# A change to a kernel

A Trainium2 kernel in raw Bass. Each change is traced through the code before it is run; then its result is given, and at the end why.

## The inputs

From the reference program:

~~~python
kernel_name = 'mk_xattn_ffn_d1_seqx_r4_2a9f97'
~~~

The reference program's inputs, by name, type and shape:

~~~text
x: float32 [4, 512, 512]
ctx_512: float32 [4, 512, 128]
L0_xattn_Wq: float32 [128, 128]
L0_xattn_Wk: float32 [128, 128]
L0_xattn_gamma_raw: float32 []
L0_ffn_router_w: float32 [8, 512]
L0_ffn_gate_w: float32 [8, 512, 352]
L0_ffn_up_w: float32 [8, 512, 352]
L0_ffn_down_w: float32 [8, 352, 512]
L0_ffn_s_gate_w: float32 [512, 704]
L0_ffn_s_gate_b: float32 [704]
L0_ffn_s_up_w: float32 [512, 704]
L0_ffn_s_up_b: float32 [704]
L0_ffn_s_down_w: float32 [704, 512]
L0_ffn_s_down_b: float32 [512]
~~~

## The kernel

This version passes the check below. Parts that the changes do not touch are left out, as marked.

~~~python
from contextlib import ExitStack
import concourse.bass as bass
from concourse import mybir
F32 = mybir.dt.float32
F16 = mybir.dt.float16
I32 = mybir.dt.int32
U32 = mybir.dt.uint32
ALU = mybir.AluOpType
ACT = mybir.ActivationFunctionType
AX = mybir.AxisListType
P = 128
NB, S, D = 4, 512, 512
TB = S // P
NT = NB * TB
T = NB * S
C = 128
KD = D // P
E, TOPK = 8, 2
I = 352
SI = 704
HEADS = 4
EPS = 1e-5
KTH = int(S * 0.3)
WIN = 8
PROBES = 5
ACT_TILES = 2
START_Z, SPAN_Z = 0.507, 1.5
XS, WS, HS = 16.0, 64.0, 4.0
XW = XS * WS
HW = HS * WS
DOWN_ROWS = [0, 128, I - P]
DOWN_ZERO = [0, 0, 2 * P - (I - P)]
SH_ROWS = [0, 128, 256, 384, 512, SI - P]
SH_ZERO = [0, 0, 0, 0, 0, 5 * P - (SI - P)]
DC, SC = len(DOWN_ROWS), len(SH_ROWS)
GU = 2 * I
GU_HI, GU_LO = 0, KD * GU
DN_HI, DN_LO = 2 * KD * GU, 2 * KD * GU + DC * D
EW = DN_LO + DC * D
SH = (E - 2) * EW
SG_HI, SG_LO = SH, SH + KD * 2 * SI
SD_HI, SD_LO = SH + 2 * KD * 2 * SI, SH + 2 * KD * 2 * SI + SC * D
BLOCKS = T * TOPK // P + E - 1
HEAD_BLOCKS = 3
RING = 8
TABLE_AT = [(0, 10), (10, 21), (21, 2 * NT)]
DUMMY = T
def weight_units():
    units = []
    for c in range(KD):
        for n, w in enumerate(("s_gate", "s_up")):
            units.append(([(w, None, c * P, SI)], SG_HI + (2 * c + n) * SI, SG_LO + (2 * c + n) * SI, SI, 0))
    for q in range(SC):
        units.append(([("s_down", None, SH_ROWS[q], D)], SD_HI + q * D, SD_LO + q * D, D, SH_ZERO[q]))
    for e in range(E):
        b = e * EW
        for c in range(KD):
            units.append(([("gate", e, c * P, I), ("up", e, c * P, I)], b + GU_HI + c * GU, b + GU_LO + c * GU, GU, 0))
        for q in range(DC):
            units.append(([("down", e, DOWN_ROWS[q], D)], b + DN_HI + q * D, b + DN_LO + q * D, D, DOWN_ZERO[q]))
    return units
UNITS = weight_units()
EARLY = 2 * KD
PER_EXPERT = KD + DC
LATE = EARLY + SC + (E - 2) * PER_EXPERT
LAST = LATE + PER_EXPERT
UNITS_AT = [SC + 10, 12, 10, 10]
assert EARLY + sum(UNITS_AT) == LATE
BY_POOL = LAST - EARLY
def stage_counts():
    at, early, out = [0, 0], [0] * 4, []
    for n, (src, *_) in enumerate(UNITS):
        if n < EARLY:
            early[n % 4] += 16 * len(src)
            out.append(early[n % 4])
        else:
            at[n % 2] += 16 * len(src)
            out.append(at[n % 2])
    return out
STAGED = stage_counts()
def build(nc, x, ctx_in, wq, wk, gamma, router, gate, up, down, s_gate, s_gate_b, s_up, s_up_b, s_down, s_down_b,
          out, xn_dram):
    es = ExitStack()
    def sb(name, shape, dt=F32):
        return es.enter_context(nc.sbuf_tensor(name, shape, dt))
    def sem(name):
        return es.enter_context(nc.semaphore(name))
    dram = {"gate": gate, "up": up, "down": down, "s_gate": s_gate, "s_up": s_up, "s_down": s_down}
    W = sb("W", [P, E * EW], F16)
    sim = sb("sim", [P, TB, S])
# ... lines 91 to 93 left out
    xb = sb("xb", [P, TB, D])
    xn = sb("xn", [P, 2, 2 * D], F16)
    ysh = sb("ysh", [P, 2, D])
# ... lines 97 to 99 left out
    stage = sb("stage", [P, 2, SI])
    below = sb("below", [P, S])
    sdb = sb("sdb", [P, 2, D], F16)
    ident = sb("ident", [P, P])
# ... lines 104 to 110 left out
    gam = sb("gam", [P, 4])
# ... lines 112 to 136 left out
    early = hS[:, :, :, :].rearrange("p s c t -> p (s c t)").bitcast(F32)[:, 0:4 * SI].rearrange("p (a n) -> p a n", a=4)
# ... lines 138 to 143 left out
    def rv(at, n):
        return rt[:, at:at + n]
# ... lines 146 to 181 left out
    bank = [es.enter_context(nc.psum_tensor(f"bank{i}", [P, 512], F32)) for i in range(8)]
# ... lines 183 to 191 left out
    d_stage = [sem(f"d_stage{i}") for i in range(2)]
# ... lines 193 to 201 left out
    s_rw = sem("s_rw")
    s_gam = sem("s_gam")
    s_cT = sem("s_cT")
    s_cTc = sem("s_cTc")
# ... lines 206 to 210 left out
    s_x1 = sem("s_x1")
# ... lines 212 to 217 left out
    s_xT = sem("s_xT")
    s_lg = sem("s_lg")
    s_lgc = sem("s_lgc")
# ... lines 221 to 224 left out
    s_hlo = sem("s_hlo")
    s_yps = sem("s_yps")
    s_y = sem("s_y")
    s_whi = sem("s_whi")
    s_wlo = sem("s_wlo")
    s_wloD = sem("s_wloD")
    s_cnt = sem("s_cnt")
# ... lines 232 to 255 left out
    N_CONST = 12
    @block.sync
    def _(sp):
        sp.dma_start(below[:, 0:C], wq).then_inc(d_w, 16)
        sp.dma_start(below[:, C:2 * C], wk).then_inc(d_w, 16)
        sp.dma_start(kT[:, :].rearrange("p (t c) -> p t c", t=TB), ctx_in[0].rearrange("(t p) c -> p t c", p=P)).then_inc(d_ctx, 16)
        def load_early(n):
            if n >= 4:
                sp.wait_ge(s_wloD, n - 3)
            (name, e, row, cols), = UNITS[n][0]
            sp.dma_start(early[:, n % 4, 0:cols], dram[name][row:row + P, :]).then_inc(d_early[n % 4], 16)
        for n in range(4):
            load_early(n)
        sp.dma_start(gam[:, 0:1], gamma.to_broadcast([P, 1])).then_inc(d_in, 16)
        sp.dma_start(ysh[0:E, 0, :], router).then_inc(d_in, 16)
        sp.dma_start(ysh[0:1, 1, :], s_down_b).then_inc(d_in, 16)
        for n, v in enumerate((s_gate_b, s_up_b)):
            for q in range(SC):
                sp.dma_start(bias[:, n, q:q + 1], v[SH_ROWS[q]:SH_ROWS[q] + P, :]).then_inc(d_in, 16)
        sp.dma_start(xb[:, :, :], x[0].rearrange("(t p) d -> p t d", p=P)).then_inc(d_x, 16)
        for n in range(4, EARLY):
            load_early(n)
        sp.wait_ge(s_zero, 1)
        sp.dma_start(xn_dram[DUMMY:DUMMY + P, :], xn[:, 0, :]).then_inc(d_zero, 16)
        sp.dma_start(out[DUMMY:DUMMY + P, :], ylast[:, 0, :]).then_inc(d_zero, 16)
        for b in range(NB):
            if b + 1 < NB:
                sp.wait_ge(s_sim, TB * (b + 1))
                sp.dma_start(kT[:, :].rearrange("p (t c) -> p t c", t=TB), ctx_in[b + 1].rearrange("(t p) c -> p t c", p=P)).then_inc(d_ctx, 16)
            for t in range(TB):
                g = TB * b + t
                sp.wait_ge(s_x1, g + 1)
                sp.dma_start(out[g * P:(g + 1) * P, :], xb[:, t, :]).then_inc(d_x1, 16)
            for t in range(TB):
                g = TB * b + t
                sp.wait_ge(s_nlo, g + 1)
                sp.dma_start(xn_dram[g * P:(g + 1) * P, :], xn[:, t % 2, :]).then_inc(d_xn[t % 2], 16)
            if b + 1 < NB:
                sp.dma_start(xb[:, :, :], x[b + 1].rearrange("(t p) d -> p t d", p=P)).then_inc(d_x, 16)
        sp.wait_ge(d_x1, 16 * NT)
        for i in range(2):
            sp.wait_ge(d_xn[i], 16 * NT // 2)
        sp.wait_ge(d_zero, 32)
    @block.gpsimd
    def _(pool):
        chain = [0]
        def link(ins):
            chain[0] += 1
            ins.then_inc(s_pool, 1)
            pool.wait_ge(s_pool, chain[0])
# ... lines 306 to 308 left out
        pool.wait_ge(s_const, 1)
        pool.tensor_copy(ident16[:, :], ident[:, :]).then_inc(s_const, 1)
        link(pool.memset(row0[:, :], 0.0))
        pool.memset(row0[0:1, :], 1.0).then_inc(s_const, 1)
# ... lines 313 to 315 left out
        units = iter(range(EARLY, LAST))
        def split_lo(n):
            src, hi, lo, cols, zero = UNITS[n]
            st = stage[:, n % 2, 0:cols]
            pool.wait_ge(s_whi, n + 1)
            link(pool.tensor_scalar(st, st, WS, 1.0, ALU.mult, ALU.mult))
            last = pool.tensor_tensor(W[:, lo:lo + cols], st, W[:, hi:hi + cols], ALU.subtract)
            if zero:
                link(last)
                link(pool.memset(W[0:zero, hi:hi + cols], 0.0))
                last = pool.memset(W[0:zero, lo:lo + cols], 0.0)
            last.then_inc(s_wlo, 1)
        def split_some(k):
            for _ in range(k):
                split_lo(next(units))
        def power(n):
            pool.wait_ge(s_var, n + 1)
            pool.tensor_tensor(rstd[:, :], pw[:, 0, :], pw[:, 1, :], ALU.pow).then_inc(s_rstd, 1)
        def add_shared(b, t, src):
            g = TB * b + t
            pool.wait_ge(s_y, g + 1)
            pool.wait_ge(d_x1, 16 * TB * (b + 1))
            pool.dma_start(out[g * P:(g + 1) * P, :], src[:, t % 2, :], accum_op=ALU.add).then_inc(d_y[t % 2], 16)
        def xn_lo(b, t):
            g = TB * b + t
            pool.wait_ge(s_nhi, g + 1)
            pool.tensor_tensor(xn[:, t % 2, D:2 * D], xb[:, t, :], xn[:, t % 2, 0:D], ALU.subtract).then_inc(s_nlo, 1)
        for b in range(NB):
            power(3 * b)
            power(3 * b + 1)
            split_some(UNITS_AT[b])
            pool.wait_ge(s_bad, b + 1)
            pool.partition_all_reduce(bad[:, 1:2], bad[:, 0:1], P, bass.bass_isa.ReduceOp.max).then_inc(s_badr, 1)
            if b:
                add_shared(b - 1, 0, ysh)
                add_shared(b - 1, 1, ysh)
            power(3 * b + 2)
            if b:
                add_shared(b - 1, 2, ysh)
            xn_lo(b, 0)
            xn_lo(b, 1)
            if b:
                add_shared(b - 1, 3, ysh)
            xn_lo(b, 2)
            xn_lo(b, 3)
        pool.wait_ge(s_A, NT)
        pool.iota(iota, [[1, P]], base=0, channel_multiplier=0, allow_small_or_imprecise_dtypes=True).then_inc(s_const, 1)
        pool.iota(io8, [[1, E]], base=0, channel_multiplier=0, allow_small_or_imprecise_dtypes=True).then_inc(s_const, 1)
        pool.iota(tok1, [[P, NT]], base=1, channel_multiplier=1, allow_small_or_imprecise_dtypes=True).then_inc(s_const, 1)
# ... lines 365 to 376 left out
        def gather(j, p):
            link2(pool.tensor_copy(gidx[:, p:p + 1], idx[:, bass.ds(j, 1)]), s_gi, j + 1)
            pool.indirect_dma_start(out=xg[p], out_offset=None, in_=xn_dram,
                                    in_offset=bass.IndirectOffsetOnAxis(ap=gidx[:, p:p + 1], axis=0)).then_inc(d_xg[p], 16)
        def scatter(j, m, p):
            if isinstance(j, int) and j == 0:
                for i in range(2):
                    pool.wait_ge(d_y[i], 16 * NT // 2)
            pool.wait_ge(s_y2, j + 1)
            if not (isinstance(j, int) and j == 0):
                pool.wait_ge(d_sc[1 - p], 16 * (m + 1) if p else 16 * m)
            link2(pool.tensor_copy(sidx[:, p:p + 1], idx[:, bass.ds(j, 1)]), s_si, j + 1)
            pool.indirect_dma_start(out=out, out_offset=bass.IndirectOffsetOnAxis(ap=sidx[:, p:p + 1], axis=0),
                                    in_=y2[:, p, :], in_offset=None, compute_op=ALU.add).then_inc(d_sc[p], 16)
        def link2(ins, s, v):
            ins.then_inc(s, 1)
            pool.wait_ge(s, v)
            pool.sem_inc(s_held, 1)
# ... lines 395 to 400 left out
        def step(j, m, p, fetch=True):
            if fetch:
                pool.wait_ge(s_x2ps, j + 1)
                gather(j + 2, p)
            if not (isinstance(j, int) and j == 0):
                scatter(j - 1, m if p else m - 1, 1 - p)
# ... lines 407 to 410 left out
    @block.scalar
    def _(act):
        loads = iter(range(EARLY, len(UNITS)))
        def load_unit(n):
            if n >= len(UNITS):
                return
            if n - 2 >= LAST:
                act.wait_ge(s_wloD, EARLY + n - 2 - LAST + 1)
            elif n - 2 >= EARLY:
                act.wait_ge(s_wlo, n - 2 - EARLY + 1)
            at = 0
            for name, e, row, cols in UNITS[n][0]:
                src = dram[name] if e is None else dram[name][e]
                act.dma_start(stage[:, n % 2, at:at + cols], src[row:row + P, :]).then_inc(d_stage[n % 2], 16)
                at += cols
        def split_hi(n):
            src, hi, lo, cols, zero = UNITS[n]
            if n == LATE:
                act.wait_ge(s_gu, NB * SC)
            if n == LAST:
                act.wait_ge(s_yps, NT)
            act.wait_ge(d_stage[n % 2], STAGED[n])
            act.activation(W[:, hi:hi + cols], stage[:, n % 2, 0:cols], ACT.Copy, scale=WS).then_inc(s_whi, 1)
            load_unit(n + 1)
        def split_some(k):
            for _ in range(k):
                split_hi(next(loads))
        load_unit(EARLY)
        act.wait_ge(s_wT, 1)
        act.activation(wqT[:, :], bank[0][:, 0:C], ACT.Copy).then_inc(s_wTc, 1)
        act.activation(wkT[:, :], bank[0][:, C:2 * C], ACT.Copy).then_inc(s_wTc, 1)
        def early_hi(n):
            src, hi, lo, cols, zero = UNITS[n]
            act.wait_ge(d_early[n % 4], STAGED[n])
            act.activation(W[:, hi:hi + cols], early[:, n % 4, 0:cols], ACT.Copy, scale=WS).then_inc(s_whi, 1)
        def small_inputs():
            act.wait_ge(s_wT, 2)
            act.activation(rwT[:, 0, :, :], bank[2][:, 0:KD * E].rearrange("p (c e) -> p c e", c=KD), ACT.Copy, scale=WS).then_inc(s_wTc, 1)
            act.wait_ge(d_in, 16 * (3 + 2 * SC))
            act.wait_ge(s_zero, 2)
            act.activation(sdb[0:1, 0, :], ysh[0:1, 1, :], ACT.Copy, scale=HW).then_inc(s_wTc, 1)
            act.activation(gam[:, 1:2], gam[:, 0:1], ACT.Sigmoid).then_inc(s_gam, 1)
        def proj(b):
            act.wait_ge(s_cT, 2 * b + 1)
            act.activation(qT[:, :], bank[0][:, :], ACT.Copy).then_inc(s_cTc, 1)
            act.wait_ge(s_cT, 2 * b + 2)
            act.activation(qT[:, :], bank[0][:, :], ACT.Copy).then_inc(s_cTc, 1)
            act.activation(kT[:, :], bank[1][:, :], ACT.Copy).then_inc(s_cTc, 1)
        def scores(b, t):
            g = TB * b + t
            act.wait_ge(s_sim, g + 1)
            if b:
                act.wait_ge(s_AT, TB * b)
                act.wait_ge(s_x1, TB * (b - 1) + t + 1)
            act.activation(sim[:, t, :], bank[t % 2][:, :], ACT.Copy).then_inc(s_simc, 1)
        def sig_scores(b, t):
            g = TB * b + t
            act.wait_ge(s_simc, g + 1)
            if g >= 2:
                act.wait_ge(s_A, g - 1)
            act.activation(sigA[:, t % 2, :], sim[:, t, :], ACT.Sigmoid, scale=1.0 / ((C / HEADS) ** 0.5 * HEADS)).then_inc(s_sigA, 1)
        def sh_sig(b, q):
            n = SC * b + q
            act.wait_ge(s_gu, n + 1)
            if n >= 2:
                act.wait_ge(s_hlo, n - 1)
            act.activation(sgt[:, q % 2, :], bank[4 + 2 * (q % 2)][:, :], ACT.Silu, bias=bias[:, 0, q:q + 1],
                           scale=1.0 / XW).then_inc(s_sg, 1)
        def sh_hi(b, q):
            n = SC * b + q
            act.wait_ge(s_t2, n + 1)
            if b and q == 0:
                act.wait_ge(s_yps, TB * b)
            act.activation(hS[:, 0, q, :], sgt[:, q % 2, :], ACT.Copy, scale=HS / XW).then_inc(s_hhi, 1)
        def xn_hi(b, t):
            g = TB * b + t
            act.wait_ge(s_xn, g + 1)
            if g >= 2:
                act.wait_ge(d_xn[t % 2], 16 * (g // 2))
                act.wait_ge(s_xnT, g - 1)
            else:
                act.wait_ge(d_zero, 32)
            act.activation(xn[:, t % 2, 0:D], xb[:, t, :], ACT.Copy).then_inc(s_nhi, 1)
        def x_T(b, t):
            g = TB * b + t
            act.wait_ge(s_xnT, g + 1)
            if b and t == 0:
                act.wait_ge(s_gu, SC * b)
            act.activation(xT[:, :, :, t * P:(t + 1) * P].rearrange("p s c t -> p (s c) t"),
                           bank[2 + t % 2][:, :].bitcast(F16).rearrange("p (c t) -> p c t", c=2 * KD), ACT.Copy).then_inc(s_xT, 1)
        def count(b, it):
            act.wait_ge(s_probe, PROBES * b + it + 1)
            for t in range(TB - ACT_TILES, TB):
                act.activation(signs[:, t - (TB - ACT_TILES), :], sim[:, t, :], ACT.Sign, bias=nprobe[:, t:t + 1],
                               accum_out=probe[:, 1, t:t + 1]).then_inc(s_cnt, 1)
        def shared_out(b, t, dst):
            g = TB * b + t
            act.wait_ge(s_yps, g + 1)
            if dst is ysh and g >= 2 or t >= 2:
                act.wait_ge(d_y[t % 2], 16 * (g // 2))
            act.activation(dst[:, t % 2, :], bank[4 + t][:, :], ACT.Copy, scale=1.0 / HW).then_inc(s_y, 1)
        proj(0)
        for t in range(TB):
            scores(0, t)
        small_inputs()
        for n in range(EARLY):
            early_hi(n)
        for b in range(NB):
            sig_scores(b, 0)
            sig_scores(b, 1)
            k = UNITS_AT[b]
            for it in range(PROBES):
                count(b, it)
                if b:
                    sh_sig(b - 1, it)
                    if it:
                        sh_hi(b - 1, it - 1)
                split_some(k // PROBES + (it < k % PROBES))
            if b:
                sh_sig(b - 1, SC - 1)
                sh_hi(b - 1, SC - 2)
                sh_hi(b - 1, SC - 1)
            if b + 1 < NB:
                proj(b + 1)
            sig_scores(b, 2)
            sig_scores(b, 3)
            if b:
                shared_out(b - 1, 0, ysh)
                shared_out(b - 1, 1, ysh)
            if b + 1 < NB:
                for t in range(TB):
                    scores(b + 1, t)
            if b:
                shared_out(b - 1, 2, ysh)
            xn_hi(b, 0)
            xn_hi(b, 1)
            x_T(b, 0)
            x_T(b, 1)
            if b:
                shared_out(b - 1, 3, ysh)
            xn_hi(b, 2)
            xn_hi(b, 3)
            x_T(b, 2)
            x_T(b, 3)
        sh_sig(NB - 1, 0)
        for q in range(SC):
            if q + 1 < SC:
                sh_sig(NB - 1, q + 1)
            if q == 0:
                act.wait_ge(s_top2, 1)
                act.activation(wt[:, 0, :], wt[:, 1, :], ACT.Sigmoid, scale=1.0 / XW).then_inc(s_wt, 1)
                act.wait_ge(s_wt, 1)
                act.activation(wt[:, 1, :], wt[:, 1, :], ACT.Sigmoid, scale=-1.0 / XW).then_inc(s_wt, 1)
            sh_hi(NB - 1, q)
        split_some(PER_EXPERT)
# ... lines 566 to 571 left out
        def routed_sig(j, p):
            act.wait_ge(s_gu2, j + 1)
            act.activation(sg2[:, p, :], bank[4 + 2 * p][:, 0:I], ACT.Silu, scale=1.0 / XW).then_inc(s_sig2, 1)
        def routed_h(j, p):
            act.wait_ge(s_h2ps, j + 1)
            if not (isinstance(j, int) and j < 2):
                act.wait_ge(s_y2ps, j - 1)
            act.activation(hT2[:, 0, :, p, :], bank[1][:, 0:DC * P].rearrange("p (c t) -> p c t", c=DC), ACT.Copy).then_inc(s_h2hi, 1)
        def routed_y(j, m, p):
            act.wait_ge(s_y2ps, j + 1)
            if not (isinstance(j, int) and j < 2):
                act.wait_ge(d_sc[p], 16 * m)
            act.activation(y2[:, p, :], bank[2 + p][:, :], ACT.Copy, scale=wcol[:, bass.ds(j, 1)]).then_inc(s_y2, 1)
        def step(j, m, p, fetch=True):
            first_block = isinstance(j, int) and j == 0
            if not first_block:
                routed_h(j - 1, 1 - p)
            routed_sig(j, p)
            if not first_block:
                routed_y(j - 1, m if p else m - 1, 1 - p)
# ... lines 592 to 597 left out
    def _(pe):
        pe.wait_ge(s_const, 1)
        pe.wait_ge(d_w, 32)
        pe.transpose(bank[0][:, 0:C], below[:, 0:C], ident[:, :])
        pe.transpose(bank[0][:, C:2 * C], below[:, C:2 * C], ident[:, :]).then_inc(s_wT, 1)
        def transpose_router():
            pe.wait_ge(d_in, 16 * (3 + 2 * SC))
            for c in range(KD):
                last = pe.transpose(bank[2][:, c * E:(c + 1) * E], ysh[0:E, 0, c * P:(c + 1) * P], ident[0:E, 0:E])
            last.then_inc(s_wT, 1)
        def proj(b):
            pe.wait_ge(d_ctx, 16 * (b + 1))
            if b == 0:
                pe.wait_ge(s_wTc, 2)
            else:
                pe.wait_ge(s_simc, TB * b)
                pe.wait_ge(s_lgc, b - 1) if b > 1 else None
            for t in range(TB):
                last = pe.transpose(bank[0][:, t * P:(t + 1) * P], kT[:, t * C:(t + 1) * C], ident[:, :])
            last.then_inc(s_cT, 1)
            pe.wait_ge(s_cTc, 3 * b + 1)
            pe.matmul(bank[0][:, :], wqT[:, :], qT[:, :], start=True, stop=True)
            pe.matmul(bank[1][:, :], wkT[:, :], qT[:, :], start=True, stop=True).then_inc(s_cT, 1)
        def scores(b, t):
            g = TB * b + t
            if t < 2:
                pe.wait_ge(s_cTc, 3 * b + 3)
            else:
                pe.wait_ge(s_simc, g - 1)
            pe.matmul(bank[t % 2][:, :], qT[:, t * P:(t + 1) * P], kT[:, :], start=True, stop=True).then_inc(s_sim, 1)
        def transpose_A(b, t):
            g = TB * b + t
            if t == 0:
                pe.wait_ge(s_A, TB * (b + 1))
            if b and t < 2:
                pe.wait_ge(s_xT, TB * b)
            elif t == 0:
                pe.wait_ge(s_rw, 1)
            if t >= 2:
                pe.wait_ge(s_x1, g - 1)
            for m in range(TB):
                last = pe.transpose(bank[2 + t % 2][:, m * P:(m + 1) * P], sim[:, m, t * P:(t + 1) * P], ident[:, :])
            last.then_inc(s_AT, 1)
        def transpose_xn(b, t):
            g = TB * b + t
            pe.wait_ge(s_nlo, g + 1)
            if t >= 2:
                pe.wait_ge(s_xT, g - 1)
            o = bank[2 + t % 2][:, :].bitcast(F16)
            for c in range(2 * KD):
                last = pe.transpose(o[:, c * P:(c + 1) * P], xn[:, t % 2, c * P:(c + 1) * P], ident16[:, :])
            last.then_inc(s_xnT, 1)
        def logits(b):
            pe.wait_ge(s_xT, TB * (b + 1))
            pe.wait_ge(s_simc, min(TB * (b + 2), NT))
            for t in range(TB):
                o = bank[0][:, t * E:(t + 1) * E]
                for c in range(KD):
                    xh, xl = (xT[:, s, c, t * P:(t + 1) * P] for s in range(2))
                    pe.matmul(o, xh, rwT[:, 0, c, :], start=(c == 0), stop=False)
                    pe.matmul(o, xh, rwT[:, 1, c, :], start=False, stop=False)
                    last = pe.matmul(o, xl, rwT[:, 0, c, :], start=False, stop=(c == KD - 1))
            last.then_inc(s_lg, 1)
        def shared_up(b, q):
            n = SC * b + q
            if n == 0:
                pe.wait_ge(s_wloD, EARLY)
            if q == 0:
                pe.wait_ge(s_xT, TB * (b + 1))
            if q >= 2:
                pe.wait_ge(s_t2, n - 1)
            elif b:
                pe.wait_ge(s_y, TB * b - 2 + 2 * q)
            for w in range(2):
                o = bank[4 + 2 * (q % 2) + w][:, :]
                for c in range(KD):
                    at = (2 * c + w) * SI + SH_ROWS[q]
                    wh, wl = W[:, SG_HI + at:SG_HI + at + P], W[:, SG_LO + at:SG_LO + at + P]
                    pe.matmul(o, wh, xT[:, 0, c, :], start=(c == 0), stop=False)
                    pe.matmul(o, wh, xT[:, 1, c, :], start=False, stop=False)
                    last = pe.matmul(o, wl, xT[:, 0, c, :], start=False, stop=(c == KD - 1))
            last.then_inc(s_gu, 1)
        def shared_down(b, t):
            if b == 0 and t == 0:
                pe.wait_ge(s_wlo, SC)
            pe.wait_ge(s_hlo, SC * (b + 1))
            o = bank[4 + t][:, :]
            pe.matmul(o, row0[:, :], sdb[:, 0, :], start=True, stop=False)
            pe.matmul(o, row0[:, :], sdb[:, 1, :], start=False, stop=False)
            for q in range(SC):
                hh, hl = (hS[:, s, q, t * P:(t + 1) * P] for s in range(2))
                wh, wl = W[:, SD_HI + q * D:SD_HI + (q + 1) * D], W[:, SD_LO + q * D:SD_LO + (q + 1) * D]
                pe.matmul(o, hh, wh, start=False, stop=False)
                pe.matmul(o, hh, wl, start=False, stop=False)
                last = pe.matmul(o, hl, wh, start=False, stop=(q == SC - 1))
            last.then_inc(s_yps, 1)
# ... lines 694 to 705 left out
        def table(n0, n1):
            for n in range(n0, n1):
                pe.wait_ge(s_oneh, n + 1)
                if n == 0:
                    pe.wait_ge(s_lgc, NB)
                pe.matmul(bank[0][:, 0:2 * BLOCKS], oneh[:, n % RING, :],
                          valh[:, n % RING, :, :].rearrange("p k b -> p (k b)"),
                          start=(n == 0), stop=(n == 2 * NT - 1)).then_inc(s_tabp, 1)
        proj(0)
        for t in range(TB):
            scores(0, t)
        transpose_router()
        for b in range(NB):
            if b:
                for q in range(SC):
                    shared_up(b - 1, q)
            if b + 1 < NB:
                proj(b + 1)
            transpose_A(b, 0)
            transpose_A(b, 1)
            if b:
                shared_down(b - 1, 0)
            transpose_A(b, 2)
            transpose_A(b, 3)
            if b:
                shared_down(b - 1, 1)
            if b + 1 < NB:
# ... lines 733 to 751 left out
        def routed_x(j, m, p):
            pe.wait_ge(d_xg[p], 16 * (m + 1))
            if isinstance(j, int) and j == 0:
                pe.wait_ge(s_route, 1)
            else:
                pe.wait_ge(s_x2, j)
            o = bank[0][:, :].bitcast(F16)
            for c in range(2 * KD):
                last = pe.transpose(o[:, c * P:(c + 1) * P], xg[p][:, c * P:(c + 1) * P], ident16[:, :])
            last.then_inc(s_x2ps, 1)
# ... lines 762 to 779 left out
        def routed_hT(j, p):
            pe.wait_ge(s_h2, j + 1)
            if not (isinstance(j, int) and j == 0):
                pe.wait_ge(s_h2lo, j)
            for c in range(DC):
                last = pe.transpose(bank[1][:, c * P:(c + 1) * P], h2[:, p, DOWN_ROWS[c]:DOWN_ROWS[c] + P], ident[:, :])
            last.then_inc(s_h2ps, 1)
# ... lines 787 to 798 left out
        def where(j):
            return pe.value_load(wbase[0:1, bass.ds(j, 1)], min_val=0, max_val=(E - 1) * EW)
        def step(j, m, p, fetch=True):
# ... lines 802 to 806 left out
            if first_block:
                pe.wait_ge(s_wlo, BY_POOL)
                pe.wait_ge(s_wloD, EARLY + PER_EXPERT)
            routed_up(j, p, where(j))
            if not first_block:
# ... lines 812 to 818 left out
    def _(dve):
        chain = [0]
        def link(ins):
            chain[0] += 1
            ins.then_inc(s_chain, 1)
            dve.wait_ge(s_chain, chain[0])
        dve.memset(xn[:, 0, :], 0.0).then_inc(s_zero, 1)
        dve.memset(sdb[:, :, :], 0.0).then_inc(s_zero, 1)
        def weight_lo(n, st):
            src, hi, lo, cols, zero = UNITS[n]
            dve.wait_ge(s_whi, n + 1)
            last = dve.scalar_tensor_tensor(W[:, lo:lo + cols], st, WS, W[:, hi:hi + cols], ALU.mult, ALU.subtract)
            if zero:
                link(last)
                link(dve.memset(W[0:zero, hi:hi + cols], 0.0))
                last = dve.memset(W[0:zero, lo:lo + cols], 0.0)
            last.then_inc(s_wloD, 1)
        dve.wait_ge(d_in, 16 * (3 + 2 * SC))
        dve.wait_ge(s_wTc, 4)
        dve.scalar_tensor_tensor(rwT[:, 1, :, :], bank[2][:, 0:KD * E].rearrange("p (c e) -> p c e", c=KD), WS,
                                 rwT[:, 0, :, :], ALU.mult, ALU.subtract)
        dve.scalar_tensor_tensor(sdb[0:1, 1, :], ysh[0:1, 1, :], HW, sdb[0:1, 0, :], ALU.mult, ALU.subtract).then_inc(s_rw, 1)
        dve.tensor_scalar(biasS[:, :, :], bias[:, :, :], XW, None, ALU.mult)
        dve.wait_ge(s_gam, 1)
        dve.wait_ge(s_const, 5)
        dve.tensor_scalar(gam[:, 2:3], gam[:, 1:2], -1.0, 1.0, ALU.mult, ALU.add)
        link(dve.tensor_scalar(gam[:, 3:4], gam[:, 1:2], 0.5, None, ALU.mult))
        for n in range(EARLY):
            weight_lo(n, early[:, n % 4, 0:UNITS[n][3]])
        def variance(src, n, eps):
            for t in range(TB):
                last = dve.bn_stats(stats[:, t, :], src[:, t, :])
            link(last)
            for t in range(TB):
                last = dve.bn_aggr(mv[:, t, :], stats[:, t, :])
            link(last)
            dve.tensor_scalar(pw[:, 0, :], mv[:, :, 1], eps, None, ALU.add).then_inc(s_var, 1)
            dve.wait_ge(s_rstd, n + 1)
        def threshold_start(b):
            dve.wait_ge(s_simc, TB * (b + 1))
            variance(sim, 3 * b, 1e-30)
            link(dve.tensor_tensor(dif[:, 0, :], mv[:, :, 1], rstd[:, :], ALU.mult))
            dve.scalar_tensor_tensor(probe[:, 0, :], dif[:, 0, :], START_Z, mv[:, :, 0], ALU.mult, ALU.add)
            dve.scalar_tensor_tensor(lo_[:, 0, :], dif[:, 0, :], -SPAN_Z, mv[:, :, 0], ALU.mult, ALU.add)
            dve.scalar_tensor_tensor(hi_[:, 0, :], dif[:, 0, :], SPAN_Z, mv[:, :, 0], ALU.mult, ALU.add)
            dve.memset(lo_[:, 1, :], float(S))
            link(dve.memset(hi_[:, 1, :], 0.0))
            dve.tensor_scalar(nprobe[:, :], probe[:, 0, :], -1.0, None, ALU.mult).then_inc(s_probe, 1)
        def threshold_probe(b, it):
            for t in range(TB - ACT_TILES):
                last = dve.tensor_scalar(above[:, t, :], sim[:, t, :], probe[:, 0, t:t + 1], None, ALU.is_ge, ALU.add,
                                         accum_out=probe[:, 1, t:t + 1])
            link(last)
            dve.wait_ge(s_cnt, ACT_TILES * (PROBES * b + it + 1))
            acts = probe[:, 1, TB - ACT_TILES:TB]
            link(dve.tensor_scalar(acts, acts, 0.5, S / 2, ALU.mult, ALU.add))
            dve.tensor_scalar(msk[:, 0, :], probe[:, 1, :], KTH - WIN / 2, None, ALU.is_ge)
            link(dve.tensor_scalar(msk[:, 1, :], probe[:, 1, :], KTH - WIN / 2, None, ALU.is_lt))
            for k, end in enumerate((lo_, hi_)):
                for w in range(2):
                    last = dve.copy_predicated(end[:, w, :], msk[:, k, :].bitcast(U32), probe[:, w, :])
            link(last)
            if it < PROBES - 1:
                link(dve.tensor_tensor(dif[:, :, :], lo_[:, :, :], hi_[:, :, :], ALU.subtract))
                link(dve.reciprocal(dif[:, 1, :], dif[:, 1, :]))
                link(dve.tensor_tensor(dif[:, 0, :], dif[:, 0, :], dif[:, 1, :], ALU.mult))
                link(dve.scalar_tensor_tensor(dif[:, 0, :], lo_[:, 1, :], KTH - WIN / 2 - 0.5, dif[:, 0, :], ALU.subtract, ALU.mult))
                dve.tensor_tensor(nprobe[:, :], dif[:, 0, :], lo_[:, 0, :], ALU.subtract)
                dve.tensor_tensor(probe[:, 0, :], lo_[:, 0, :], dif[:, 0, :], ALU.subtract).then_inc(s_probe, 1)
                dve.wait_ge(s_probe, PROBES * b + it + 2)
# ... lines 889 to 903 left out
        def threshold_below(t):
            if t < TB - ACT_TILES:
                link(dve.tensor_scalar(below[:, :], sim[:, t, :], hi_[:, 0, t:t + 1], -3e38, ALU.is_ge, ALU.mult))
                link(dve.tensor_tensor(below[:, :], below[:, :], sim[:, t, :], ALU.add))
            else:
                link(dve.tensor_scalar(below[:, :], sim[:, t, :], hi_[:, 0, t:t + 1], None, ALU.is_ge, ALU.add,
                                       accum_out=hi_[:, 1, t:t + 1]))
                link(dve.scalar_tensor_tensor(below[:, :], below[:, :], -3e38, sim[:, t, :], ALU.mult, ALU.add))
            link(dve.max(top[:, t, :], below[:, :]))
# ... lines 913 to 935 left out
        def layer_norm_x(b):
            dve.wait_ge(d_x, 16 * (b + 1))
            variance(xb, 3 * b + 1, EPS)
            link(dve.tensor_scalar(aff[:, 0, :], rstd[:, :], gam[:, 2:3], None, ALU.mult))
            link(dve.scalar_tensor_tensor(aff[:, 1, :], mv[:, :, 0], -1.0, aff[:, 0, :], ALU.mult, ALU.mult))
            link(dve.tensor_scalar(aff[:, 0, :], aff[:, 0, :], 1.0, None, ALU.add))
            for t in range(TB):
                last = dve.tensor_scalar(xb[:, t, :], xb[:, t, :], aff[:, 0, t:t + 1], aff[:, 1, t:t + 1], ALU.mult, ALU.add)
            link(last)
        def mask(b):
            for t in range(TB):
                g = TB * b + t
                dve.wait_ge(s_sigA, g + 1)
                dve.scalar_tensor_tensor(sim[:, t, :], sim[:, t, :], thr[:, t:t + 1], sigA[:, t % 2, :], ALU.is_ge,
                                         ALU.mult).then_inc(s_A, 1)
        def residual(b):
            dve.wait_ge(s_A, TB * (b + 1))
            for t in range(TB):
                g = TB * b + t
                link(dve.scalar_tensor_tensor(xb[:, t, :], sim[:, t, :], gam[:, 3:4], xb[:, t, :], ALU.mult, ALU.add))
                dve.wait_ge(s_AT, g + 1)
                dve.scalar_tensor_tensor(xb[:, t, :], bank[2 + t % 2][:, :], gam[:, 3:4], xb[:, t, :], ALU.mult,
                                         ALU.add).then_inc(s_x1, 1)
            dve.wait_ge(s_x1, TB * (b + 1))
        def normalise(b):
            variance(xb, 3 * b + 2, EPS)
            link(dve.tensor_scalar(rstd[:, :], rstd[:, :], XS, None, ALU.mult))
            link(dve.scalar_tensor_tensor(aff[:, 1, :], mv[:, :, 0], -1.0, rstd[:, :], ALU.mult, ALU.mult))
            dve.wait_ge(d_x1, 16 * TB * (b + 1))
            for t in range(TB):
                dve.tensor_scalar(xb[:, t, :], xb[:, t, :], rstd[:, t:t + 1], aff[:, 1, t:t + 1], ALU.mult,
                                  ALU.add).then_inc(s_xn, 1)
        def largest_logits(b):
            dve.wait_ge(s_lg, b + 1)
            tiles = slice(TB * b, TB * (b + 1))
            dve.tensor_copy(lg[:, tiles, :], bank[0][:, 0:TB * E].rearrange("p (t e) -> p t e", t=TB)).then_inc(s_lgc, 1)
            dve.wait_ge(s_lgc, b + 1)
            for g in range(TB * b, TB * (b + 1)):
                last = dve.max(mx[:, g, :], lg[:, g, :])
            link(last)
            for g in range(TB * b, TB * (b + 1)):
                last = dve.max_index(mxi[:, g, :], mx[:, g, :], lg[:, g, :])
            link(last)
        def shared_lo(b, q):
            n = SC * b + q
            dve.wait_ge(s_hhi, n + 1)
            dve.scalar_tensor_tensor(hS[:, 1, q, :], sgt[:, q % 2, :], HS / XW, hS[:, 0, q, :], ALU.mult,
                                     ALU.subtract).then_inc(s_hlo, 1)
        def shared_hidden(b, q):
            n = SC * b + q
            if q:
                shared_lo(b, q - 1)
            dve.wait_ge(s_sg, n + 1)
            dve.scalar_tensor_tensor(sgt[:, q % 2, :], bank[5 + 2 * (q % 2)][:, :], biasS[:, 1, q:q + 1], sgt[:, q % 2, :],
                                     ALU.add, ALU.mult).then_inc(s_t2, 1)
            if q == SC - 1:
                shared_lo(b, q)
        for b in range(NB):
            threshold_start(b)
            if b:
                largest_logits(b - 1)
            for it in range(PROBES):
                threshold_probe(b, it)
                if b:
                    shared_hidden(b - 1, it)
                if it == 0:
                    layer_norm_x(b)
# ... lines 1003 to 1063 left out
        def routed_x(j, p):
            dve.wait_ge(s_x2ps, j + 1)
            if not (isinstance(j, int) and j < 2):
                dve.wait_ge(s_gu2, j - 1)
            dve.tensor_copy(xT2[:, p, :, :, :].rearrange("p s c t -> p (s c t)").bitcast(F32), bank[0][:, :]).then_inc(s_x2, 1)
        def routed_hidden(j, p):
            dve.wait_ge(s_sig2, j + 1)
            if not (isinstance(j, int) and j < 2):
                dve.wait_ge(s_h2ps, j - 1)
            dve.scalar_tensor_tensor(h2[:, p, :], bank[5 + 2 * p][:, 0:I], HS / XW, sg2[:, p, :], ALU.mult,
                                     ALU.mult).then_inc(s_h2, 1)
        def routed_h(j, p):
            dve.wait_ge(s_h2hi, j + 1)
            dve.tensor_tensor(hT2[:, 1, :, p, :], bank[1][:, 0:DC * P].rearrange("p (c t) -> p c t", c=DC),
                              hT2[:, 0, :, p, :], ALU.subtract).then_inc(s_h2lo, 1)
        def step(j, m, p, fetch=True):
            first_block = isinstance(j, int) and j == 0
            if not first_block:
                routed_h(j - 1, 1 - p)
            if first_block or not (isinstance(j, int) and j == BLOCKS - 1):
                routed_x(j + 1, 1 - p)
            routed_hidden(j, p)
# ... lines 1086 to 1092 left out
def run_blocks(eng, step):
    for j in range(HEAD_BLOCKS):
        step(j, j // 2, j % 2)
    with eng.Fori(0, (BLOCKS - HEAD_BLOCKS - 2) // 2) as i:
        step(2 * i + HEAD_BLOCKS, i + HEAD_BLOCKS // 2, 1)
        step(2 * i + (HEAD_BLOCKS + 1), i + (HEAD_BLOCKS // 2 + 1), 0)
    for j in (BLOCKS - 2, BLOCKS - 1):
        step(j, j // 2, j % 2, fetch=False)
def kernel(**inputs):
# ... lines 1102 to 1112 left out
    for name, shape in shapes.items():
        arrays[name + "_in"] = np.ascontiguousarray(inputs[name]).reshape(shape)
        args.append(nc.dram_tensor(name + "_in", shape, F32, kind="ExternalInput").ap())
    out = nc.dram_tensor("out_dram", (T + P, D), F32, kind="ExternalOutput").ap()
    xn_dram = nc.dram_tensor("xn_dram", (T + P, 2 * D), mybir.dt.float16, kind="Internal").ap()
# ... lines 1118 to 1121 left out
~~~

## The check

Each version is built for the chip and then run in the instruction-level simulator with its race detector on. The run must end, and the outputs must be finite and agree with the reference within bounds. A version can fail by a data race, a semaphore race, a deadlock, NaN or inf, wrong values, a read of memory that it has not written, or a refusal by the build. The simulator fills memory that was never written with NaN and refuses most reads of bytes that still belong to an earlier tile.

## Change 1, to the kernel above

~~~diff
--- before.py
+++ after.py
@@ -44,6 +44,7 @@
 HEAD_BLOCKS = 3
 RING = 8
 TABLE_AT = [(0, 10), (10, 21), (21, 2 * NT)]
+AT_BANK = [2, 3, 0, 1]
 DUMMY = T
 def weight_units():
     units = []
@@ -64,8 +65,9 @@
 PER_EXPERT = KD + DC
 LATE = EARLY + SC + (E - 2) * PER_EXPERT
 LAST = LATE + PER_EXPERT
-UNITS_AT = [SC + 10, 12, 10, 10]
-assert EARLY + sum(UNITS_AT) == LATE
+UNITS_AT = [([3, 2, 2, 2, 2], [], 2, 3), ([1] * 5, [1, 1, 1, 1, 0], 1, 1), ([1] * 5, [1, 1, 1, 0, 0], 1, 1), ([1] * 5, [1, 1, 1, 1, 0], 1, 1)]
+IN_WINDOW = [sum(a) + sum(b) + c + d for a, b, c, d in UNITS_AT]
+assert EARLY + sum(IN_WINDOW) == LATE
 BY_POOL = LAST - EARLY
 def stage_counts():
     at, early, out = [0, 0], [0] * 4, []
@@ -225,6 +227,7 @@
     s_hlo = sem("s_hlo")
     s_yps = sem("s_yps")
     s_y = sem("s_y")
+    s_ehi = sem("s_ehi")
     s_whi = sem("s_whi")
     s_wlo = sem("s_wlo")
     s_wloD = sem("s_wloD")
@@ -273,8 +276,25 @@
             for q in range(SC):
                 sp.dma_start(bias[:, n, q:q + 1], v[SH_ROWS[q]:SH_ROWS[q] + P, :]).then_inc(d_in, 16)
         sp.dma_start(xb[:, :, :], x[0].rearrange("(t p) d -> p t d", p=P)).then_inc(d_x, 16)
-        for n in range(4, EARLY):
-            load_early(n)
+        units = iter(range(EARLY, len(UNITS)))
+        def load_units(k):
+            for _ in range(k):
+                n = next(units)
+                if n - 2 >= LAST:
+                    sp.wait_ge(s_wloD, EARLY + n - 2 - LAST + 1)
+                elif n - 2 >= EARLY:
+                    sp.wait_ge(s_wlo, n - 2 - EARLY + 1)
+                at = 0
+                for name, e, row, cols in UNITS[n][0]:
+                    src = dram[name] if e is None else dram[name][e]
+                    sp.dma_start(stage[:, n % 2, at:at + cols], src[row:row + P, :]).then_inc(d_stage[n % 2], 16)
+                    at += cols
+        load_units(2)
+        load_early(4)
+        load_early(5)
+        load_units(2)
+        load_early(6)
+        load_early(7)
         sp.wait_ge(s_zero, 1)
         sp.dma_start(xn_dram[DUMMY:DUMMY + P, :], xn[:, 0, :]).then_inc(d_zero, 16)
         sp.dma_start(out[DUMMY:DUMMY + P, :], ylast[:, 0, :]).then_inc(d_zero, 16)
@@ -282,6 +302,7 @@
             if b + 1 < NB:
                 sp.wait_ge(s_sim, TB * (b + 1))
                 sp.dma_start(kT[:, :].rearrange("p (t c) -> p t c", t=TB), ctx_in[b + 1].rearrange("(t p) c -> p t c", p=P)).then_inc(d_ctx, 16)
+            load_units(IN_WINDOW[b] - (4 if b == 0 else 0))
             for t in range(TB):
                 g = TB * b + t
                 sp.wait_ge(s_x1, g + 1)
@@ -292,6 +313,7 @@
                 sp.dma_start(xn_dram[g * P:(g + 1) * P, :], xn[:, t % 2, :]).then_inc(d_xn[t % 2], 16)
             if b + 1 < NB:
                 sp.dma_start(xb[:, :, :], x[b + 1].rearrange("(t p) d -> p t d", p=P)).then_inc(d_x, 16)
+        load_units(2 * PER_EXPERT)
         sp.wait_ge(d_x1, 16 * NT)
         for i in range(2):
             sp.wait_ge(d_xn[i], 16 * NT // 2)
@@ -317,7 +339,7 @@
         def split_lo(n):
             src, hi, lo, cols, zero = UNITS[n]
             st = stage[:, n % 2, 0:cols]
-            pool.wait_ge(s_whi, n + 1)
+            pool.wait_ge(s_whi, n - EARLY + 1)
             link(pool.tensor_scalar(st, st, WS, 1.0, ALU.mult, ALU.mult))
             last = pool.tensor_tensor(W[:, lo:lo + cols], st, W[:, hi:hi + cols], ALU.subtract)
             if zero:
@@ -341,23 +363,27 @@
             pool.wait_ge(s_nhi, g + 1)
             pool.tensor_tensor(xn[:, t % 2, D:2 * D], xb[:, t, :], xn[:, t % 2, 0:D], ALU.subtract).then_inc(s_nlo, 1)
         for b in range(NB):
+            counted, chunked, masked, ended = UNITS_AT[b]
             power(3 * b)
+            split_some(counted[0])
             power(3 * b + 1)
-            split_some(UNITS_AT[b])
+            split_some(sum(counted[1:]) + sum(chunked))
             pool.wait_ge(s_bad, b + 1)
             pool.partition_all_reduce(bad[:, 1:2], bad[:, 0:1], P, bass.bass_isa.ReduceOp.max).then_inc(s_badr, 1)
+            split_some(masked)
             if b:
                 add_shared(b - 1, 0, ysh)
                 add_shared(b - 1, 1, ysh)
             power(3 * b + 2)
-            if b:
-                add_shared(b - 1, 2, ysh)
             xn_lo(b, 0)
             xn_lo(b, 1)
             if b:
-                add_shared(b - 1, 3, ysh)
+                add_shared(b - 1, 2, ysh)
             xn_lo(b, 2)
             xn_lo(b, 3)
+            if b:
+                add_shared(b - 1, 3, ysh)
+            split_some(ended)
         pool.wait_ge(s_A, NT)
         pool.iota(iota, [[1, P]], base=0, channel_multiplier=0, allow_small_or_imprecise_dtypes=True).then_inc(s_const, 1)
         pool.iota(io8, [[1, E]], base=0, channel_multiplier=0, allow_small_or_imprecise_dtypes=True).then_inc(s_const, 1)
@@ -411,18 +437,6 @@
     @block.scalar
     def _(act):
         loads = iter(range(EARLY, len(UNITS)))
-        def load_unit(n):
-            if n >= len(UNITS):
-                return
-            if n - 2 >= LAST:
-                act.wait_ge(s_wloD, EARLY + n - 2 - LAST + 1)
-            elif n - 2 >= EARLY:
-                act.wait_ge(s_wlo, n - 2 - EARLY + 1)
-            at = 0
-            for name, e, row, cols in UNITS[n][0]:
-                src = dram[name] if e is None else dram[name][e]
-                act.dma_start(stage[:, n % 2, at:at + cols], src[row:row + P, :]).then_inc(d_stage[n % 2], 16)
-                at += cols
         def split_hi(n):
             src, hi, lo, cols, zero = UNITS[n]
             if n == LATE:
@@ -431,18 +445,16 @@
                 act.wait_ge(s_yps, NT)
             act.wait_ge(d_stage[n % 2], STAGED[n])
             act.activation(W[:, hi:hi + cols], stage[:, n % 2, 0:cols], ACT.Copy, scale=WS).then_inc(s_whi, 1)
-            load_unit(n + 1)
         def split_some(k):
             for _ in range(k):
                 split_hi(next(loads))
-        load_unit(EARLY)
         act.wait_ge(s_wT, 1)
         act.activation(wqT[:, :], bank[0][:, 0:C], ACT.Copy).then_inc(s_wTc, 1)
         act.activation(wkT[:, :], bank[0][:, C:2 * C], ACT.Copy).then_inc(s_wTc, 1)
         def early_hi(n):
             src, hi, lo, cols, zero = UNITS[n]
             act.wait_ge(d_early[n % 4], STAGED[n])
-            act.activation(W[:, hi:hi + cols], early[:, n % 4, 0:cols], ACT.Copy, scale=WS).then_inc(s_whi, 1)
+            act.activation(W[:, hi:hi + cols], early[:, n % 4, 0:cols], ACT.Copy, scale=WS).then_inc(s_ehi, 1)
         def small_inputs():
             act.wait_ge(s_wT, 2)
             act.activation(rwT[:, 0, :, :], bank[2][:, 0:KD * E].rearrange("p (c e) -> p c e", c=KD), ACT.Copy, scale=WS).then_inc(s_wTc, 1)
@@ -450,9 +462,10 @@
             act.wait_ge(s_zero, 2)
             act.activation(sdb[0:1, 0, :], ysh[0:1, 1, :], ACT.Copy, scale=HW).then_inc(s_wTc, 1)
             act.activation(gam[:, 1:2], gam[:, 0:1], ACT.Sigmoid).then_inc(s_gam, 1)
-        def proj(b):
+        def context_T(b):
             act.wait_ge(s_cT, 2 * b + 1)
             act.activation(qT[:, :], bank[0][:, :], ACT.Copy).then_inc(s_cTc, 1)
+        def proj(b):
             act.wait_ge(s_cT, 2 * b + 2)
             act.activation(qT[:, :], bank[0][:, :], ACT.Copy).then_inc(s_cTc, 1)
             act.activation(kT[:, :], bank[1][:, :], ACT.Copy).then_inc(s_cTc, 1)
@@ -509,49 +522,58 @@
             if dst is ysh and g >= 2 or t >= 2:
                 act.wait_ge(d_y[t % 2], 16 * (g // 2))
             act.activation(dst[:, t % 2, :], bank[4 + t][:, :], ACT.Copy, scale=1.0 / HW).then_inc(s_y, 1)
+        context_T(0)
         proj(0)
         for t in range(TB):
             scores(0, t)
         small_inputs()
-        for n in range(EARLY):
+        for n in range(4):
             early_hi(n)
         for b in range(NB):
+            counted, chunked, masked, ended = UNITS_AT[b]
             sig_scores(b, 0)
             sig_scores(b, 1)
-            k = UNITS_AT[b]
             for it in range(PROBES):
                 count(b, it)
+                split_some(counted[it])
+                if b == 0 and it in (1, 2):
+                    early_hi(2 * it + 2)
+                    early_hi(2 * it + 3)
                 if b:
                     sh_sig(b - 1, it)
                     if it:
                         sh_hi(b - 1, it - 1)
-                split_some(k // PROBES + (it < k % PROBES))
+                    split_some(chunked[it])
+                if b + 1 < NB and it == 1:
+                    context_T(b + 1)
+                if b + 1 < NB and it == 2:
+                    proj(b + 1)
             if b:
                 sh_sig(b - 1, SC - 1)
                 sh_hi(b - 1, SC - 2)
                 sh_hi(b - 1, SC - 1)
-            if b + 1 < NB:
-                proj(b + 1)
             sig_scores(b, 2)
             sig_scores(b, 3)
+            split_some(masked)
             if b:
                 shared_out(b - 1, 0, ysh)
                 shared_out(b - 1, 1, ysh)
             if b + 1 < NB:
                 for t in range(TB):
                     scores(b + 1, t)
-            if b:
-                shared_out(b - 1, 2, ysh)
             xn_hi(b, 0)
             xn_hi(b, 1)
+            if b:
+                shared_out(b - 1, 2, ysh)
             x_T(b, 0)
             x_T(b, 1)
-            if b:
-                shared_out(b - 1, 3, ysh)
             xn_hi(b, 2)
             xn_hi(b, 3)
+            if b:
+                shared_out(b - 1, 3, ysh)
             x_T(b, 2)
             x_T(b, 3)
+            split_some(ended)
         sh_sig(NB - 1, 0)
         for q in range(SC):
             if q + 1 < SC:
@@ -605,23 +627,28 @@
             for c in range(KD):
                 last = pe.transpose(bank[2][:, c * E:(c + 1) * E], ysh[0:E, 0, c * P:(c + 1) * P], ident[0:E, 0:E])
             last.then_inc(s_wT, 1)
-        def proj(b):
+        def context_T(b):
             pe.wait_ge(d_ctx, 16 * (b + 1))
             if b == 0:
                 pe.wait_ge(s_wTc, 2)
             else:
                 pe.wait_ge(s_simc, TB * b)
-                pe.wait_ge(s_lgc, b - 1) if b > 1 else None
+                if b > 1:
+                    pe.wait_ge(s_lgc, b - 1)
             for t in range(TB):
                 last = pe.transpose(bank[0][:, t * P:(t + 1) * P], kT[:, t * C:(t + 1) * C], ident[:, :])
             last.then_inc(s_cT, 1)
+        def proj(b):
             pe.wait_ge(s_cTc, 3 * b + 1)
             pe.matmul(bank[0][:, :], wqT[:, :], qT[:, :], start=True, stop=True)
             pe.matmul(bank[1][:, :], wkT[:, :], qT[:, :], start=True, stop=True).then_inc(s_cT, 1)
         def scores(b, t):
             g = TB * b + t
+            if t == 0:
+                pe.wait_ge(s_cTc, 3 * b + 3)
             if t < 2:
-                pe.wait_ge(s_cTc, 3 * b + 3)
+                if b:
+                    pe.wait_ge(s_x1, TB * (b - 1) + t + 3)
             else:
                 pe.wait_ge(s_simc, g - 1)
             pe.matmul(bank[t % 2][:, :], qT[:, t * P:(t + 1) * P], kT[:, :], start=True, stop=True).then_inc(s_sim, 1)
@@ -629,14 +656,15 @@
             g = TB * b + t
             if t == 0:
                 pe.wait_ge(s_A, TB * (b + 1))
-            if b and t < 2:
-                pe.wait_ge(s_xT, TB * b)
-            elif t == 0:
-                pe.wait_ge(s_rw, 1)
-            if t >= 2:
-                pe.wait_ge(s_x1, g - 1)
+                if b:
+                    pe.wait_ge(s_xT, TB * b)
+                else:
+                    pe.wait_ge(s_rw, 1)
+                pe.wait_ge(s_cTc, 3 * min(b + 2, NB))
+                if b:
+                    pe.wait_ge(s_lgc, b)
             for m in range(TB):
-                last = pe.transpose(bank[2 + t % 2][:, m * P:(m + 1) * P], sim[:, m, t * P:(t + 1) * P], ident[:, :])
+                last = pe.transpose(bank[AT_BANK[t]][:, m * P:(m + 1) * P], sim[:, m, t * P:(t + 1) * P], ident[:, :])
             last.then_inc(s_AT, 1)
         def transpose_xn(b, t):
             g = TB * b + t
@@ -711,6 +739,7 @@
                 pe.matmul(bank[0][:, 0:2 * BLOCKS], oneh[:, n % RING, :],
                           valh[:, n % RING, :, :].rearrange("p k b -> p (k b)"),
                           start=(n == 0), stop=(n == 2 * NT - 1)).then_inc(s_tabp, 1)
+        context_T(0)
         proj(0)
         for t in range(TB):
             scores(0, t)
@@ -719,14 +748,16 @@
             if b:
                 for q in range(SC):
                     shared_up(b - 1, q)
-            if b + 1 < NB:
-                proj(b + 1)
-            transpose_A(b, 0)
-            transpose_A(b, 1)
-            if b:
+                    if b + 1 < NB and q == 1:
+                        context_T(b + 1)
+                    if b + 1 < NB and q == 2:
+                        proj(b + 1)
                 shared_down(b - 1, 0)
-            transpose_A(b, 2)
-            transpose_A(b, 3)
+            else:
+                context_T(1)
+                proj(1)
+            for t in range(TB):
+                transpose_A(b, t)
             if b:
                 shared_down(b - 1, 1)
             if b + 1 < NB:
@@ -826,7 +857,10 @@
         dve.memset(sdb[:, :, :], 0.0).then_inc(s_zero, 1)
         def weight_lo(n, st):
             src, hi, lo, cols, zero = UNITS[n]
-            dve.wait_ge(s_whi, n + 1)
+            if n < EARLY:
+                dve.wait_ge(s_ehi, n + 1)
+            else:
+                dve.wait_ge(s_whi, n - EARLY + 1)
             last = dve.scalar_tensor_tensor(W[:, lo:lo + cols], st, WS, W[:, hi:hi + cols], ALU.mult, ALU.subtract)
             if zero:
                 link(last)
@@ -843,8 +877,6 @@
         dve.wait_ge(s_const, 5)
         dve.tensor_scalar(gam[:, 2:3], gam[:, 1:2], -1.0, 1.0, ALU.mult, ALU.add)
         link(dve.tensor_scalar(gam[:, 3:4], gam[:, 1:2], 0.5, None, ALU.mult))
-        for n in range(EARLY):
-            weight_lo(n, early[:, n % 4, 0:UNITS[n][3]])
         def variance(src, n, eps):
             for t in range(TB):
                 last = dve.bn_stats(stats[:, t, :], src[:, t, :])
@@ -954,7 +986,7 @@
                 g = TB * b + t
                 link(dve.scalar_tensor_tensor(xb[:, t, :], sim[:, t, :], gam[:, 3:4], xb[:, t, :], ALU.mult, ALU.add))
                 dve.wait_ge(s_AT, g + 1)
-                dve.scalar_tensor_tensor(xb[:, t, :], bank[2 + t % 2][:, :], gam[:, 3:4], xb[:, t, :], ALU.mult,
+                dve.scalar_tensor_tensor(xb[:, t, :], bank[AT_BANK[t]][:, :], gam[:, 3:4], xb[:, t, :], ALU.mult,
                                          ALU.add).then_inc(s_x1, 1)
             dve.wait_ge(s_x1, TB * (b + 1))
         def normalise(b):
@@ -991,11 +1023,14 @@
             if q == SC - 1:
                 shared_lo(b, q)
         for b in range(NB):
+            if b:
+                largest_logits(b - 1)
             threshold_start(b)
-            if b:
-                largest_logits(b - 1)
             for it in range(PROBES):
                 threshold_probe(b, it)
+                if b == 0 and 2 * it < EARLY:
+                    for n in (2 * it, 2 * it + 1):
+                        weight_lo(n, early[:, n % 4, 0:UNITS[n][3]])
                 if b:
                     shared_hidden(b - 1, it)
                 if it == 0:
~~~

### Trace

1. Hunks in order.
   - `AT_BANK = [2, 3, 0, 1]` is added. `UNITS_AT` becomes tuples and `IN_WINDOW` holds their sums.
   - Semaphore `s_ehi` is new.
   - Sync takes over the `stage` loads (`load_units`): 2 + 2 units mixed with early loads 4 to 7, `IN_WINDOW[b]` per window (4 fewer in window 0) ahead of the x1 stores, and 14 at the end.
   - Pool: `s_whi` threshold is rebased by EARLY. Splits are spread into counted, chunked, masked and ended, and `add_shared` 2 and 3 move later.
   - Scalar: loads are removed, `early_hi` signals `s_ehi`, `context_T` is cut from `proj`, and the splits are spread.
   - Tensor: the same cut, `scores` waits on `s_x1`, and `transpose_A` uses banks 2, 3, 0, 1.
   - Vector: `weight_lo` waits on `s_ehi` or `s_whi` and moves between probes. Residual reads `AT_BANK`. `largest_logits` comes before `threshold_start`.

2. Constants. EARLY = 8, SC = 6, PER_EXPERT = 4 + 3 = 7, LATE = 8 + 6 + 42 = 56, LAST = 63. `IN_WINDOW[0]` = 11 + 0 + 2 + 3 = 16. Window 1 gives 5 + 4 + 1 + 1 = 11, window 2 gives 5 + 3 + 2 = 10, window 3 gives 5 + 4 + 2 = 11. The sum is 48 and 8 + 48 = 56, so the assert holds.

3. Do the early loads still protect their slots? `load_early(4)` waits `s_wloD` >= 1, and `weight_lo(0)` waits `s_ehi` >= 1, so both readers of slot 0 are done. Closed by `sp.wait_ge(s_wloD, n - 3)`.

4. Can Sync start up without a cycle? Units 8 and 9 load with no wait, since n - 2 is 6 and 7. Early 4 and 5 need `s_wloD` 1 and 2, which Vector gives after probe 0. That probe needs Scalar's `count(0, 0)`, which precedes `split_some(3)`. Unit 10 needs `s_wlo` >= 1, from Pool's `split_lo(8)` after `s_whi` 1. Scalar's `split_hi(10)` then gets its data, Pool finishes unit 10, and `power(1)` releases `layer_norm_x(0)`. No cycle so far.

5. Early 6 and 7 need `s_wloD` 3 and 4. Vector gives them after probe 1, whose `count(0, 1)` comes before Scalar's units 11 and 12. Sync passes `s_zero`, issues the dummy stores, waits `s_sim` >= 4 and loads the next context. Scalar's `early_hi(4)` to `early_hi(7)` come at trips 1 and 2, and Vector's matching `weight_lo` at trips 2 and 3. The order is consistent.

6. Do banks 0 and 1 collide with the new A transposes? In window 0, `transpose_A(0, 0)` waits `s_cTc` >= 6, so Scalar has read both projection banks. `transpose_A(0, 2)` writes bank 0, and residual reads `bank[AT_BANK[2]]`, which is bank 0. `scores(1, 0)` then waits `s_x1` >= 3 and `scores(1, 1)` waits `s_x1` >= 4. These are the releases of banks 0 and 1. In window 1, `context_T(2)` waits `s_lgc` >= 1, so logits 0 have left bank 0. The bank change holds on the printed lines. The Tensor lines after `if b + 1 < NB:` (733 to 751) are left out.

7. Now Sync's window order: `load_units(IN_WINDOW[b] - (4 if b == 0 else 0))` stands before the loop that waits `s_x1` and stores to `out`, and before the loop that stores `xn`. Can the last unit of a window be loaded at that point? In window 0 the call takes 12 units. The iterator has given 8 to 11, so it gives 12 to 23.

8. Thresholds by hand:
   - Unit 12: `s_wlo` >= 12 - 2 - 8 + 1 = 3.
   - Unit 18: 9.
   - Unit 22: 13.
   - Unit 23: 14.

   Value 14 needs the lower half of unit 21 finished on Pool.

9. Pool's window 0, from `([3, 2, 2, 2, 2], [], 2, 3)`:
   - `split_some(counted[0])` handles 8 to 10.
   - `split_some(sum(counted[1:]) + sum(chunked))` handles 11 to 18, making `s_wlo` 11.
   - `split_some(masked)` handles 19 and 20, making `s_wlo` 13.
   - Then come `power(2)` and `xn_lo(0, 0)` to `xn_lo(0, 3)`.
   - Only then does `split_some(ended)` handle 21 to 23.

   So 14 comes after all four `xn_lo` calls. Scalar agrees: `split_hi(21)` stands after `x_T(b, 3)`.

10. Can Pool reach `split_some(ended)` while Sync waits for 14? `xn_lo(0, 0)` waits `s_nhi` >= 1, from Scalar's `xn_hi(0, 0)`, which waits `s_xn` >= 1. Vector gives `s_xn` inside `normalise(0)` after `dve.wait_ge(d_x1, 16 * TB * (b + 1))`, that is 64. The only printed increments of `d_x1` are Sync's four `out` stores in this window, and they stand behind the load of unit 23.

11. Is that load really earlier on the same queue? `sp.wait_ge(s_wlo, n - 2 - EARLY + 1)` is executed by Sync in program order, so no store after it is issued. The loop is: Sync waits `s_wlo` 14; Pool waits `s_nhi` 1; Scalar waits `s_xn` 1; Vector waits `d_x1` 64; Sync. There is a second link as well: `xn_hi(0, 2)` needs `d_xn[0]` >= 16, also issued by Sync after the loads.

12. Could another increment lift `s_wlo` to 14? Its printed increment is `last.then_inc(s_wlo, 1)` in `split_lo`, once per unit. Vector's `weight_lo` adds to `s_wloD`. The off-by-one was also tested: 8 to 20 is 13 units, one short of 14.

13. Do later windows share this? Window 1 holds 24 to 34, with 33 masked and 34 ended. Loading 34 needs unit 32, the last counted one, so it would pass. Only window 0, with three ended units, closes the loop, because `stage` has two slots.

14. Remaining places. `shared_out(b - 1, 3)` waits `d_y[1]` for `add_shared(b - 1, 1)`, which Pool issues earlier. Moving `largest_logits` forward needs `s_lg` from a Tensor part that is left out, but window 0 does not use it. No race was found before the stall: slot reuse in `stage` follows `s_wlo`, which itself follows `s_whi`.

15. Weighing: the cycle of steps 8 to 11 is met in the first window on every schedule and depends on no timing. The forecast is that the run stops with Sync at the load of unit 23, Vector at `d_x1` >= 64, and Scalar and Pool behind them, so a deadlock is expected.

Verdict before the run: it deadlocks (chance of passing: 3 in 100).

### Result

The version deadlocked.

~~~text
DeadlockException: Deadlock detected!
simulate(): machine quiescent with 61 timeline(s) still parked — deadlock:
  core 0 I-123: parked on SemWait { wait: SyncWait { sync_type: semaphore, id: 155, ant_name: Some("s_wlo"), wait_mode: sem_ge_imm, wait_value: Some(14), wait_reg: None }, receive_overhead_ns: 0 }
  core 0 I-1617: parked on SemWait { wait: SyncWait { sync_type: semaphore, id: 160, ant_name: Some("s_nlo"), wait_mode: sem_ge_imm, wait_value: Some(1), wait_reg: None }, receive_overhead_ns: 29 }
~~~

## Trying a fix

Steps 8 to 11 found it: Sync is parked on `s_wlo` 14 for unit 23, before the stores that lead to `xn_lo`; the `s_nlo` 1 wait is Tensor's `transpose_xn(0, 0)`. A repair must issue that load after the window's stores, while units 12 to 22 stay early.

~~~diff
--- before.py
+++ after.py
@@ -303,5 +303,6 @@
                 sp.wait_ge(s_sim, TB * (b + 1))
                 sp.dma_start(kT[:, :].rearrange("p (t c) -> p t c", t=TB), ctx_in[b + 1].rearrange("(t p) c -> p t c", p=P)).then_inc(d_ctx, 16)
-            load_units(IN_WINDOW[b] - (4 if b == 0 else 0))
+            held = max(UNITS_AT[b][3] - 2, 0)
+            load_units(IN_WINDOW[b] - held - (4 if b == 0 else 0))
             for t in range(TB):
                 g = TB * b + t
@@ -314,4 +315,5 @@
             if b + 1 < NB:
                 sp.dma_start(xb[:, :, :], x[b + 1].rearrange("(t p) d -> p t d", p=P)).then_inc(d_x, 16)
+            load_units(held)
         load_units(2 * PER_EXPERT)
         sp.wait_ge(d_x1, 16 * NT)
~~~

`held` is 1 in window 0 and 0 later, so the unit order and the total stay the same. Units 21 and 22 need `s_wlo` 12 and 13, both given by splits ahead of `xn_lo`. Unit 23 then follows the `out` and `xn` stores, and Pool reaches 14 without it. The printed later windows show no further cycle. The main risk is the order of the left-out Tensor and Vector lines, which the first stall may have hidden, so a pass is likely but not certain. Chance of passing: 82 in 100.

The patched version passed the check.

The run confirms that the waits can all be met once unit 23 is loaded later, and that no fault the check can see was hidden behind the stall; the patched version was not run on a chip. The patch cures the cycle and drops no wait. It gives up only the early issue of that one load, now also behind the next `x` load. The try says that a repair must issue that load after the window's stores, which is too strict: moving unit 21 from ended to masked in `UNITS_AT[0]` would bring `s_wlo` to 14 ahead of the `xn_lo` calls and also break the cycle (not run).

## Why change 1 failed

The deciding rule comes from the code: a wait in one engine's stream holds back everything after it. In the earlier passing kernel Scalar issued these loads through `load_unit(n + 1)` after each split, so Sync's stores stood behind no stage load. The cycle lies in semaphore waits alone, and the hang-debugging page of the Trainium skill lists an unsatisfiable set of waits as a cause of hangs. A chip would hang too (not run).

The trace in hindsight. The decisive step is 9, which places units 21 to 23 after the `xn_lo` calls; steps 8, 10 and 11 supply the threshold and close the loop. Recounted, these four hold.

Step 13 also holds: unit 34 needs `s_wlo` >= 25, reached with unit 32. The patched version agrees, since its `held` is 0 for windows 1 to 3 and their loads still stand ahead of the stores.

The first result settles the doubt of step 12: `s_wlo` did not reach the awaited value. Steps 6 and 14 rested partly on left-out Tensor lines, and the failing run stopped in window 0. The patched version ran through all windows with those bank and order changes in place and passed, so no second fault showed there.

To carry over. When buffer loads move onto a queue that also issues stores others wait for, work out the wait value of the last load placed ahead of those stores. Then check that the consumer reaches it without needing the stores.
